# A change to a kernel

A Trainium2 kernel in raw Bass. Each change is traced through the code before it is run; then its result is given, and at the end why.

## The inputs

From the reference program:

~~~python
kernel_name = 'mk_xattn_ffn_d2_seqx_r4_66c015'
~~~

The reference program's inputs, by name, type and shape:

~~~text
x: float32 [2, 1024, 256]
ctx_768: float32 [2, 77, 192]
mask_BxS_bf1: bool [2, 1024]
mask_BxS2_bf1: bool [2, 77]
L0_xattn_Wq: float32 [256, 256]
L0_xattn_bq: float32 [256]
L0_xattn_Wkv: float32 [512, 192]
L0_xattn_bkv: float32 [512]
L0_xattn_Wo: float32 [256, 256]
L0_xattn_bo: float32 [256]
L0_ffn_Wg: float32 [8, 256]
L0_ffn_W1: float32 [8, 1024, 256]
L0_ffn_b1: float32 [8, 1024]
L0_ffn_Wo: float32 [256, 512]
L0_ffn_bo: float32 [256]
L1_xattn_Wq: float32 [256, 128]
L1_xattn_Wk: float32 [192, 128]
L1_xattn_Wv: float32 [192, 256]
L1_xattn_W_film_in: float32 [256, 512]
L1_xattn_b_film_in: float32 [512]
L1_xattn_W_film_out: float32 [256, 512]
L1_xattn_b_film_out: float32 [512]
L1_xattn_g_norm_in: float32 [256]
L1_xattn_b_norm_in: float32 [256]
L1_xattn_g_norm_out: float32 [256]
L1_xattn_b_norm_out: float32 [256]
L1_xattn_g_ffn: float32 [256]
L1_xattn_b_ffn: float32 [256]
L1_xattn_W1: float32 [256, 1024]
L1_xattn_b1: float32 [1024]
L1_xattn_W2: float32 [1024, 256]
L1_xattn_b2: float32 [256]
L1_xattn_log_dt: float32 [256]
L1_xattn_A_re: float32 [256, 64]
L1_xattn_A_im: float32 [256, 64]
L1_xattn_C_re: float32 [256, 64]
L1_xattn_C_im: float32 [256, 64]
L1_xattn_D_skip: float32 [256]
L1_xattn_mod_gate: float32 []
L1_ffn_w_gate: float32 [256, 8]
L1_ffn_w_expert: float32 [256, 256]
L1_ffn_b_expert: float32 [256]
~~~

## The kernel

This version passes the check below. Parts that the changes do not touch are left out, as marked.

~~~python
import math
from contextlib import ExitStack
import concourse.bass as bass
from concourse import mybir
P = 128
NB, L, D = 2, 1024, 256
NT, TB = NB * L // P, L // P
KD = D // P
BLK = 512
NBLK = NB * L // BLK
S2, DC = 77, 192
CC = DC // 2
H0, DH0 = 16, 16
HG = 8
GW = HG * S2
BW = GW // 2
NCH = 5
NE, HID0 = 8, 512
# ... lines 19 to 25 left out
NSEL = 2
ST = (NSEL * NB * L + NE * (P - 1)) // P
FLOOR = -0.5 + 1.0 / 512
# ... lines 29 to 33 left out
HG_BANK = ((2, 3, 4, 5), (2, 3, 0, 1))
S_ORDER = ((0, 0), (1, 0), (2, 1), (3, 1), (0, 1), (1, 1), (2, 0), (3, 0))
ARENA = 37144
SCAT = 4
# ... lines 38 to 43 stand in the diff
BF16 = mybir.dt.bfloat16
I32, U32 = mybir.dt.int32, mybir.dt.uint32
U8 = mybir.dt.uint8
ALU = mybir.AluOpType
ACT = mybir.ActivationFunctionType
AX = mybir.AxisListType.X
# ... lines 50 to 53 left out
    def done(self, ins):
        self.n += 1
        ins.then_inc(self.sem, 1)
    def settle(self):
        self.eng.wait_ge(self.sem, self.n)
def build(nc, d, out, last="F"):
    ctx = ExitStack()
    with ctx:
        def sb(name, shape, dt=F32):
            return ctx.enter_context(nc.sbuf_tensor(name, shape, dt))
        def sem(name):
            return ctx.enter_context(nc.semaphore(name))
        stages = "ABCDEF"[:"ABCDEF".index(last) + 1]
        ps = ctx.enter_context(nc.psum_tensor("ps", [P, 8, BLK], F32))
        X = sb("X", [P, NT, D])
# ... lines 69 to 74 stand in the diff
        ramps = sb("ramps", [P, 2, R])
        trir = sb("trir", [P, P])
        halfpi = sb("halfpi", [P, 1])
        wq0, wo0 = sb("wq0", [P, KD, D]), sb("wo0", [P, KD, D])
        wk0, wv0 = sb("wk0", [CC, 2, D]), sb("wv0", [CC, 2, D])
        bias0 = sb("bias0", [P, 3, KD])
        ctxT = sb("ctxT", [CC, 2, NB * S2])
        wg0, wof = sb("wg0", [P, KD, NE]), sb("wof", [P, 4, D])
        wq1, wk1, wv1 = sb("wq1", [P, D]), sb("wk1", [CC, 2, P]), sb("wv1", [CC, 2, D])
        b1 = sb("b1", [P, HID1 // P])
        gb_ffn = sb("gb_ffn", [P, 2, KD])
        wx = sb("wx", [P, KD, D + NE])
        rows = sb("rows", [P, 9, D])
        BO0, BOF, GNI, BNI, GNO, BNO, B2, DSKIP, BEXP = range(9)
        mgate = sb("mgate", [P, 1])
        b1p = sb("b1p", [P, HID1 // P])
        tmask8, vmask8 = sb("tmask8", [P, NT], U8), sb("vmask8", [P, NB, S2], U8)
        bstat = sb("bstat", [P, TB + 2, 6])
        mv = sb("mv", [P, 3 * TB, 2])
        rstd = sb("rstd", [P, 3 * TB])
        arena = sb("arena", [P, ARENA])
        class Region:
            def __init__(self, at=0):
                self.at = at
            def take(self, *dims):
                n = math.prod(dims)
                v = arena[:, self.at:self.at + n]
                self.at += n
                assert self.at <= ARENA, self.at
                names = "abcd"[:len(dims)]
                if len(dims) > 1:
                    kw = {c: k for c, k in zip(names, dims)}
                    v = v.rearrange(f"p ({' '.join(names)}) -> p {' '.join(names)}", **kw)
                return v
        ra = Region()
        kblk, vblk = ra.take(2, NB, GW), ra.take(2, NB, GW)
        vwo = ra.take(NB, 2 * NCH, D)
        zA, zTA, qT = ra.take(TB, D), ra.take(KD, L), ra.take(2, L)
        Pb, PT = ra.take(4, GW), ra.take(2, NCH * P)
        kvT = ra.take(2, 2, NB * S2)
        mxA, smA = ra.take(4, HG), ra.take(4, HG)
        w1all = Region(ARENA - KD * NE * 2 * HID0).take(KD, NE, 2 * HID0)
        assert ra.at <= ARENA - KD * NE * 2 * HID0
        rb = Region()
        rb.take(8 * KW * R)
        rkern = Region()
        Pr, Pi, Qr, Qi = (rkern.take(KW, R) for _ in range(4))
        tk = [rkern.take(KW * R) for _ in range(4)]
        assert rkern.at == rb.at
        KT = rb.take(R, NS)
        zB = Region(2 * NB * GW).take(NT, D)
        assert TB * D <= 2 * NB * GW and (2 * NB * GW + NT * D) <= rkern.at
        zTB = rb.take(2, KD, BLK)
        xg, xTg = rb.take(2, D), rb.take(2, KD, P)
        sig, gt, bof = rb.take(2, HID0), rb.take(2, HID0), rb.take(2, D)
        rt = [rb.take(NT, NE) for _ in range(12)]
        r1 = [rb.take(NT) for _ in range(8)]
        r8 = [rb.take(NE) for _ in range(6)]
        pos = rb.take(NSEL, NT)
# ... lines 134 to 148 stand in the diff
        onerow = sb("onerow", [1, P], BF16)
        iota, pcol = sb("iota", [P, P]), sb("pcol", [P, 1])
        rk = Region()
# ... lines 152 to 154 left out
        keep_k = rk.at
        kp = sb("kp", [P, 20, P])
# ... lines 157 to 161 left out
        rc = Region(keep_k)
        U, XIN = rc.take(NT, D), rc.take(NT, D)
        AT, VW = rc.take(NT * P), rc.take(NB, 2, 2 * D)
        keep_c = rc.at
        uT = rc.take(2, KD, P)
        wqk = rc.take(KD, NB, SW)
        filmS = Region(rc.at).take(2, 2 * D)
# ... lines 169 to 179 left out
        keep_kl = rc.at
        wfilm = Region(keep_kl).take(KD, 2, 2 * D)
        FX = Region(keep_kl).take(16, P)
        XS0 = Region(keep_kl + 2048).take(4, 2, 2, D)
        yg = [Region(at).take(NSEL, 4, HID0) for at in (0, keep_k + NT * D, keep_kl + 2048, 0)]
        G, GT = Region(keep_kl + 2048 + 4096).take(2, HID0), Region(keep_k + 12 * D).take(2, 4, P)
        SD = Region(keep_kl - (L // P) * D).take(2, 2, 2 * D)
        rd = Region(keep_c)
        YF0, FI = rd.take(4, 4, D), rd.take(16, P)
        assert rd.at <= keep_kl - (L // P) * D
        XS1 = Region(keep_k + NT * D).take(4, 2, 2, D)
        YF1 = Region(keep_kl + 2048).take(4, 4, D)
        Hs = Region(keep_kl + 2048 + 4096).take(2, BLK)
        re_ = Region(keep_kl - (L // P) * D)
        xnE, xT = re_.take(4, D), re_.take(KD, BLK)
        hT = Region(keep_c).take(HID1 // P, BLK)
        rw = Region(keep_k - 4 * L)
        w1, w2 = rw.take(KD, HID1), rw.take(HID1 // P, D)
        rf = Region(keep_k + NT * D)
        zF, zTF = rf.take(2, 4, D), rf.take(KD, BLK)
        rf = Region()
        yF = rf.take(NT, D)
        lg, oh, r16 = rf.take(NT, NE), rf.take(NT, NE), rf.take(6, NT)
        assert rf.at <= keep_k - 4 * L
        fs = Region(keep_kl).take(8, NT, NE)
        scr_z = nc.dram_tensor("scr_z", [NT * P, D], F32, kind="Internal").ap()
        scr_g = nc.dram_tensor("scr_g", [(NSEL * NT + ST) * P, HID0], F32, kind="Internal").ap()
        scr_k = nc.dram_tensor("scr_k", [L, D], F32, kind="Internal").ap()
        names = """x_in0 x_in1 consts_in wA_in wB_in wC_in wE_in rows_in kparam_in dft_in
# ... lines 209 to 216 stand in the diff
            top_neg top_full exC ex_sum weighted xn_ready film_sb attn_ready AT_ps AT_sb film_ps xin_ready maskC vw_zero bfilm_in
            dfx_in sd_ready xf_ps xf_sb yf_ready inv_ps hs_sb unfolded fo_ps xt_ready
            lnE_stats lnE_rstd zE_ready xTE_ps xTE_sb b1p_ps b1p_sb hE_ps hE_sb oE_ps oE_read
# ... lines 220 to 225 left out
        def prow(name):
            return d[name].rearrange("(o d) -> o d", o=1).broadcast_to([P, D])
# ... lines 228 to 235 left out
        def ln_stats(v, own, src, n, at, signal, bs=0):
# ... lines 237 to 239 left out
            for j in range(n):
                ins = v.bn_aggr(mv[:, at + j, :], bstat[:, bs + j, :])
            ins.then_inc(s[signal], 1)
        def ln_rstd(p, own, n, at, stats, count, signal):
            p.wait_ge(s[stats], count)
            own.done(p.tensor_scalar(rstd[:, at:at + n], mv[:, at:at + n, 1], EPS, None, ALU.add))
            own.settle()
            p.tensor_tensor(rstd[:, at:at + n], rstd[:, at:at + n], neghalf[:, 0:n], ALU.pow).then_inc(s[signal], 1)
# ... lines 248 to 255 left out
        def bank(i, n=BLK):
            return ps[:, i, 0:n]
        @block.sync
        def _(sp):
# ... lines 260 to 272 left out
            sp.wait_ge(s["b1_zero"], 1)
# ... lines 274 to 296 left out
            sp.wait_ge(s["b1r_ready"], 3)
# ... lines 298 to 304 left out
            if "B" in stages:
                for i in range(NBLK):
                    sp.wait_ge(s["zB_ready"], 4 * i + 4)
                    sp.dma_start(scr_z.rearrange("(t p) n -> p t n", p=P)[:, 4 * i:4 * i + 4, :], zB[:, 4 * i:4 * i + 4, :])\
                        .then_inc(s["z_out"], 16)
                stage_end("sync", sp)
            if "C" in stages:
                for i in range(2):
                    sp.wait_ge(s[f"gs{i}"], 16 * ((ST + 1 - i) // 2))
# ... lines 314 to 355 left out
        def _(pe):
            def mm(o, l, r, first, final):
                return pe.matmul(o, l, r, start=first, stop=final)
# ... lines 359 to 381 left out
            for b in range(NB):
# ... lines 383 to 408 left out
                for step in range(NU + 3):
                    if step < NU:
# ... lines 411 to 413 left out
                        for c in range(2):
                            ins = mm(ps[:, 2 * (u % 2) + c, 0:BW], qT[:, g, t * P:(t + 1) * P],
                                     kblk[:, g, b, c * BW:(c + 1) * BW], True, True)
                        ins.then_inc(s["scores_ready"], 1)
                    if 0 <= step - 2 < NU:
# ... lines 419 to 422 left out
                        for c in range(NCH):
                            m = min(P, GW - c * P)
                            ins = pe.transpose(ps[0:m, 4 + c // 4, (c % 4) * P:(c % 4) * P + P],
                                               Pb[:, u % 4, c * P:c * P + m], ident[:])
                        ins.then_inc(s["pt_ps"], 1)
                    if 0 <= step - 3 < NU:
# ... lines 429 to 433 left out
                        for c in range(NCH):
                            m = min(P, GW - c * P)
                            ins = mm(ps[:, 6 + T % 2, 0:D], PT[0:m, u % 2, c * P:(c + 1) * P], vwo[0:m, b, g * NCH + c, :],
                                     g == 0 and c == 0, g == 1 and c == NCH - 1)
                        ins.then_inc(s["oA_ps"], 1)
# ... lines 439 to 445 stand in the diff
                            if n >= 2:
                                pe.wait_ge(s["zTB_sb"], n - 1)
# ... lines 448 to 478 stand in the diff
                def turn_x(u):
                    pe.wait_ge(s[f"gx{u % 2}"], 16 * (u // 2 + 1))
                    if u >= 2:
                        pe.wait_ge(s["xTg_sb"], u - 1)
                    for k in range(KD):
                        ins = pe.transpose(ps[:, 5 + u % 2, k * P:(k + 1) * P],
                                           xg[:, u % 2, k * P:(k + 1) * P], ident[:])
# ... lines 486 to 488 left out
                for st in range(ST + 2):
                    if st < ST:
# ... lines 491 to 495 left out
                        for half in range(2):
                            cols = slice(half * HID0, (half + 1) * HID0)
                            o = bank(2 * (u % 2) + half)
                            mm(o, picked[:, u:u + 1].broadcast_to([BROWS, P]), b1r[:, cols], True, False)
                            for k in range(KD):
                                ins = mm(o, xTg[:, u % 2, k, :],
                                         w1all[:, k, bass.ds(e, 1), cols].rearrange("p o n -> p (o n)"), False, k == KD - 1)
                        ins.then_inc(s["h_ps"], 1)
                        if u + 2 < ST:
# ... lines 505 to 519 left out
            if "C" in stages:
# ... lines 521 to 578 left out
                for step in range(NT + 1):
# ... lines 580 to 583 left out
                    if step >= 1:
# ... lines 585 to 588 left out
                        pe.transpose(ps[0:S2, 4, 0:P], a77[:, n % 2, :], ident[:]).then_inc(s["AT_ps"], 1)
# ... lines 590 to 725 left out
            if "F" in stages:
# ... lines 727 to 730 left out
                ohf = oh.rearrange("p t e -> p (t e)")
# ... lines 732 to 734 left out
                mm(bank(5, NT * NE), ones[:], ohf, True, True).then_inc(s["cum_ps"], 1)
        @block.scalar
        def _(a):
            own = Steps(a, s["own_a"])
            def copy(o, i):
                return a.activation(o, i, ACT.Copy)
# ... lines 741 to 746 left out
            for b in range(NB):
# ... lines 748 to 752 left out
                for h in range(2):
                    for g in range(2):
                        n = (b * 2 + h) * 2 + g
                        a.wait_ge(s["qT_ps"], n + 1)
                        a.activation(qT[:, g, h * BLK:(h + 1) * BLK], bank(6 + n % 2), ACT.Identity,
                                     bias=bias0[:, 0, g:g + 1]).then_inc(s["qT_sb"], 1)
                if b == 0:
                    for vb in range(NB):
                        for g in range(2):
                            for c in range(NCH):
                                n, m = (vb * 2 + g) * NCH + c, min(P, GW - c * P)
                                a.wait_ge(s["vwo_ps"], n + 1)
                                copy(vwo[0:m, vb, g * NCH + c, :], ps[0:m, 4 + n % 4, 0:D]).then_inc(s["vwo_sb"], 1)
                NU = 2 * TB
                for step in range(NU + 2):
                    if step < NU:
                        u = b * NU + step
                        a.wait_ge(s["scores_read"], u + 1)
                        a.activation(Pb[:, u % 4, :], Pb[:, u % 4, :], ACT.Exp, scale=1.0 / math.sqrt(DH0))\
                            .then_inc(s["probs_exp"], 1)
                    if step >= 2:
# ... lines 774 to 777 left out
                        last_rows = GW - 4 * P
                        own.done(copy(PT[:, u % 2, 0:4 * P], bank(4)))
                        copy(PT[0:last_rows, u % 2, 4 * P:5 * P], ps[0:last_rows, 5, 0:P]).then_inc(s["pt_sb"], 1)
            stage_end("scalar", a)
# ... lines 782 to 803 stand in the diff
                        a.wait_ge(s["h_ps"], u - 1)
                    copy(xTg[:, u % 2, :, :].rearrange("p k c -> p (k c)"), ps[:, 5 + u % 2, 0:D])\
                        .then_inc(s["xTg_sb"], 1)
# ... lines 807 to 816 left out
                for st in range(ST + 2):
                    if st < ST:
# ... lines 819 to 822 left out
                        a.activation(sig[:, u % 2, :], bank(2 * (u % 2) + 1), ACT.Sigmoid).then_inc(s["sig_ready"], 1)
                        if u + 2 < ST:
# ... lines 825 to 839 left out
                    if 0 <= c < KCH and part == 3:
                        a.wait_ge(s["kv_arg"], 2 * c + 2)
                        for mag in (Pr, Qr):
                            a.activation(mag, mag, ACT.Exp).then_inc(s["mag_ready"], 1)
                stage_end("scalar", a)
            if "C" in stages:
                a.wait_ge(s["prepC_ps"], 1)
                copy(k1T[:, :], bank(0, NB * S2)).then_inc(s["prepC_sb"], 1)
                for g in range(2):
                    a.wait_ge(s["prepC_ps"], 2 + g)
                    copy(vT1[:, g, :], bank(1 + g, NB * S2)).then_inc(s["prepC_sb"], 1)
                for b in range(NB):
                    for g in range(2):
                        a.wait_ge(s["prepC_ps"], 4 + 2 * b + g)
                        copy(wqk[:, g, b, :], bank(4 + 2 * b + g, SW)).then_inc(s["prepC_sb"], 1)
                for T in range(NT):
# ... lines 856 to 858 left out
                    copy(GT[:, T % 2, :, :].rearrange("p f c -> p (f c)"), bank(4 + T % 2)).then_inc(s["sumT_sb"], 1)
                def put_uT(n):
# ... lines 861 to 863 left out
                    copy(uT[:, n % 2, :, :].rearrange("p k c -> p (k c)"), ps[:, n % 2, 0:D]).then_inc(s["uT_sb"], 1)
# ... lines 865 to 868 left out
                def put_spectrum(i):
                    a.wait_ge(s["xf_ps"], i + 1)
                    copy(XS0[:, i // 2, i % 2, :, :].rearrange("p j n -> p (j n)"), bank(5)).then_inc(s["xf_sb"], 1)
# ... lines 872 to 874 left out
                for n in range(NT + 1):
# ... lines 876 to 895 left out
                    if n:
# ... lines 897 to 900 left out
                        copy(AT[0:S2, T * P:(T + 1) * P], ps[0:S2, 4, 0:P]).then_inc(s["AT_sb"], 1)
                        if T < TB:
                            a.wait_ge(s["ks_ps"], T + 1)
                            copy((KS0r, KS0i)[T // 4][:, T % 4, :], ps[:, 5, 0:D]).then_inc(s["ks_sb"], 1)
# ... lines 905 to 909 left out
                        copy(filmS[:, T % 2, :], bank(6 + T % 2)).then_inc(s["film_sb"], 1)
                put_spectrum(7)
                stage_end("scalar", a)
            if "D" in stages:
                a.wait_ge(s["sd_ready"], 4)
                for i, (m, ri) in enumerate(S_ORDER):
                    a.wait_ge(s["xf_ps"], 8 + i + 1)
                    copy(XS1[:, m, ri, :, :].rearrange("p j n -> p (j n)"), bank(i % 4)).then_inc(s["xf_sb"], 1)
                def put_H(b):
                    for q in range(2):
# ... lines 920 to 922 left out
                        copy(Hs[:, q, :], bank(HG_BANK[b][2 * q])).then_inc(s["hs_sb"], 1)
                put_H(0)
            if "E" in stages:
# ... lines 926 to 940 left out
                for i in range(NBLK):
# ... lines 942 to 953 left out
                    if i + 1 < NBLK:
                        put_xT(i + 1)
            if "F" in stages:
                put_zTF(NBLK - 2)
                put_zTF(NBLK - 1)
                a.wait_ge(s["lgF"], 1)
                a.activation(fs[:, 1], fs[:, 0], ACT.Exp).then_inc(s["lgF_exp"], 1)
        @block.gpsimd
        def _(p):
# ... lines 963 to 965 left out
                p.wait_ge(s["xbE"], n + 1)
                p.tensor_tensor(X[:, n, :], X[:, n, :], oE[:, n % 2, :], ALU.add).then_inc(s["xE_done"], 1)
            p.memset(b1s[0], 0.0).then_inc(s["b1_zero"], 1)
            own.done(p.memset(neghalf[:], -0.5))
            own.done(p.memset(negone[:], -1.0))
            own.done(p.memset(ones[:], 1.0))
            own.done(p.memset(onerow[:], 1.0))
            own.done(p.memset(halfpi[:], math.pi / 2))
            own.settle()
            def front_A(b):
                ln_rstd(p, own, TB, 0, "lnA_stats", b + 1, "lnA_rstd")
            def bias_A(T):
# ... lines 978 to 980 left out
            for b in range(NB):
                p.wait_ge(s["zA_ready"], (b + 1) * TB)
                for st in range(2 * TB):
                    if b == 0 and st == 8:
                        front_A(1)
                    if b == 1 and st == 8 and "B" in stages:
                        ln_rstd(p, own, TB, 0, "lnB_stats", 1, "lnB_rstd")
# ... lines 988 to 991 left out
                    pv = Pb[:, u % 4, :].rearrange("p (h k) -> p h k", h=HG)
                    p.tensor_tensor(pv, pv, smA[:, u % 4, :].unsqueeze(2).broadcast_to([P, HG, S2]), ALU.mult)\
                        .then_inc(s["probs_norm"], 1)
# ... lines 995 to 1008 stand in the diff
                    if st < ST:
                        if st >= 2:
                            p.wait_ge(s["xTg_ps"], st - 1)
                        p.indirect_dma_start(xg[:, st % 2, :], None, scr_z,
                                             bass.IndirectOffsetOnAxis(ap=idsU[:, st:st + 1], axis=0))\
                            .then_inc(s[f"gx{st % 2}"], 16)
                    if st >= SCAT:
                        u = st - SCAT
                        p.wait_ge(s["g_ready"], u + 1)
                        p.indirect_dma_start(scr_g, bass.IndirectOffsetOnAxis(ap=destU[:, u:u + 1], axis=0),
                                             gt[:, u % 2, :], None).then_inc(s[f"gs{u % 2}"], 16)
# ... lines 1020 to 1025 stand in the diff
                    c, part = (st - KOFF) // KPARTS, (st - KOFF) % KPARTS
                    if 0 <= c < KCH and part == 5:
                        p.wait_ge(s["kp_par"], 1)
                        if c:
                            p.wait_ge(s["k_ps"], 2 * c)
                        for i, dst in enumerate((Pr, Qr)):
                            p.tensor_tensor(dst.rearrange("p (j c) r -> p j c r", j=2), chan(6, c),
                                            ramps[:, i, :].unsqueeze(1).unsqueeze(1).broadcast_to([P, 2, 16, R]), ALU.mult)\
# ... lines 1034 to 1121 left out
        def _(v):
            own = Steps(v, s["own_v"])
            def tt(o, x, y, op):
                own.done(v.tensor_tensor(o, x, y, op))
            def ts(o, x, c1, c2, op0, op1=ALU.bypass):
                own.done(v.tensor_scalar(o, x, c1, c2, op0, op1) if c2 is not None else v.tensor_scalar(o, x, c1, None, op0))
            def stt(o, x, c, y, op0, op1):
                return v.scalar_tensor_tensor(out=o, in0=x, scalar=c, in1=y, op0=op0, op1=op1)
            def bc(x, n):
                return x.unsqueeze(2).broadcast_to([x.shape[0], x.shape[1], n])
            def earlier_tiles(a, b, totals):
                own.done(v.memset(a, 0.0))
                own.settle()
                own.done(v.tensor_copy(a[:, 1:NT, :], totals[:, 0:NT - 1, :]))
                own.settle()
                shift = 1
                while shift < NT:
                    own.done(v.tensor_copy(b[:, 0:shift, :], a[:, 0:shift, :]))
                    tt(b[:, shift:NT, :], a[:, shift:NT, :], a[:, 0:NT - shift, :], ALU.add)
                    own.settle()
                    a, b, shift = b, a, 2 * shift
                return a
# ... lines 1144 to 1165 left out
            def split_bias(i):
                v.wait_ge(s["b1_in"], 48)
# ... lines 1168 to 1171 left out
                v.tensor_copy(b1r[part, :], x[part, :]).then_inc(s["b1r_ready"], 1)
                v.wait_ge(s["b1r_ready"], i + 1)
                if i < 2:
                    tt(rest[part, :], x[part, :], b1r[part, :], ALU.subtract)
                    own.settle()
            def front_B(b):
                ln_stats(v, own, lambda j: X[:, b * TB + j, :], TB, TB * b, "lnB_stats")
                v.wait_ge(s["lnB_rstd"], b + 1)
                for t in range(TB):
                    n = b * TB + t
                    normalise(v, zB[:, n, :], X[:, n, :], n).then_inc(s["zB_ready"], 1)
            front_A(0)
            v.wait_ge(s["consts_in"], 16 * 9)
            for i in range(2):
                for g in range(2):
                    v.wait_ge(s["kv_sb"], 2 * i + g + 1)
                    for b in range(NB):
                        v.tensor_tensor((kblk, vblk)[i][:, g, b, :].rearrange("p (h k) -> p h k", h=HG),
                                        kvT[:, i, g, b * S2:(b + 1) * S2].unsqueeze(1).broadcast_to([P, HG, S2]),
                                        bc(mask16[:], S2), ALU.mult).then_inc(s["kblk_ready"], 1)
            for b in range(NB):
                NU = 2 * TB
                for step in range(NU + 4):
# ... lines 1195 to 1201 left out
                    elif "B" in stages:
                        norm_within(step, lambda j: X[:, j, :], lambda j: zB[:, j, :], "zB_ready",
                                    "lnB_stats", ("lnB_rstd", 1), ("vwo_ps", 4 * NCH))
                    if step < NU:
# ... lines 1206 to 1208 left out
                        own.done(v.tensor_reduce(mxA[:, u % 4, :].rearrange("p (c h) -> p c h", c=2), sv, AX, ALU.max))
# ... lines 1210 to 1212 left out
                        v.tensor_tensor(Pb[:, u % 4, :].rearrange("p (c h k) -> p c h k", c=2, h=4), sv,
                                        mxA[:, u % 4, :].rearrange("p (c h) -> p c h", c=2).unsqueeze(3)
                                        .broadcast_to([P, 2, 4, S2]), ALU.subtract).then_inc(s["scores_read"], 1)
                    if 1 <= step <= NU:
                        u = b * NU + step - 1
                        v.wait_ge(s["probs_exp"], u + 1)
                        own.done(v.tensor_reduce(smA[:, u % 4, :], Pb[:, u % 4, :].rearrange("p (h k) -> p h k", h=HG), AX, ALU.add))
# ... lines 1220 to 1223 left out
                        v.wait_ge(s["oA_ps"], 2 * T + 2)
                        v.wait_ge(s["xbA"], T + 1)
                        v.tensor_tensor(X[:, T, :], X[:, T, :], ps[:, 6 + T % 2, 0:D], ALU.add).then_inc(s["xA_done"], 1)
# ... lines 1227 to 1233 stand in the diff
                    own.done(v.tensor_reduce(o, x, AX, kind))
                    own.settle()
                def tts(o, x, y, kind):
                    tt(o, x, y, kind)
                    own.settle()
# ... lines 1239 to 1327 stand in the diff
                    own.settle()
                    tt(o, o, r, ALU.subtract)
                    own.settle()
                    return stt(r, o, -1.0, o, ALU.mult, ALU.max)
# ... lines 1332 to 1337 left out
                def op(o, x, y, kind):
                    tt(q(o), q(x), q(y), kind)
                    own.settle()
                def turns(o, r, x):
                    ts(r, x, ROUND, -ROUND, ALU.add, ALU.add)
                    own.settle()
                    tt(o, x, r, ALU.subtract)
                    own.settle()
                def coefficients():
# ... lines 1347 to 1350 left out
                    ts(q(13), q(13), 1 / (2 * math.pi), None, ALU.mult)
                    own.settle()
                    turns(q(TURN), q(14), q(13))
                    stt(q(ABS), q(TURN), -1.0, q(TURN), ALU.mult, ALU.max).then_inc(s["kp_par"], 1)
# ... lines 1355 to 1389 left out
                for st in range(ST + 2):
                    if st < ST:
# ... lines 1392 to 1395 left out
                        v.tensor_tensor(gt[:, u % 2, :], bank(2 * (u % 2)), sig[:, u % 2, :], ALU.mult).then_inc(s["g_ready"], 1)
# ... lines 1397 to 1429 left out
            if "C" in stages:
# ... lines 1431 to 1437 left out
                for b in range(NB):
                    v.tensor_tensor(kb1[:, b, :].rearrange("p (h k) -> p h k", h=H1),
                                    k1T[:, b * S2:(b + 1) * S2].unsqueeze(1).broadcast_to([P, H1, S2]),
                                    bc(mask32[:], S2), ALU.mult).then_inc(s["prepC_v"], 1)
# ... lines 1442 to 1463 left out
                def film_rows():
# ... lines 1465 to 1470 left out
                    for b in range(NB):
                        for io in range(2):
# ... lines 1473 to 1483 left out
                            v.nop().then_inc(s["prepC_v"], 1)
# ... lines 1485 to 1505 left out
                for step in range(NT + 1):
# ... lines 1507 to 1515 left out
                    for r in range(TOPK // 8):
                        if n < NT:
                            cur = S if r == 0 else Rr
                            before = own.n
                            for h in range(H1):
                                if r:
                                    v.wait_ge(own.sem, before - H1 + h + 1)
                                own.done(v.max(top[:, par, h, 8 * r:8 * r + 8], hv(cur)[:, h, :]))
                            for h in range(H1):
                                v.wait_ge(own.sem, before + h + 1)
# ... lines 1526 to 1530 left out
                    if n < NT:
                        v.nop().then_inc(s["top_full"], 1)
                    if 2 <= step <= 9:
                        m = step - 2
                        v.wait_ge(s["ks_sb"], m + 1)
                        v.tensor_tensor((KSCr, KSCi)[m // 4][:, m % 4, :], ps[:, 5, D:2 * D], (KS0r, KS0i)[m // 4][:, m % 4, :],
                                        (ALU.add, ALU.subtract)[m % 4 // 2]).then_inc(s["ks_done"], 1)
# ... lines 1538 to 1553 left out
            if "D" in stages:
# ... lines 1555 to 1595 left out
                def second_block_end(b, r):
# ... lines 1597 to 1604 left out
                    v.tensor_tensor(Z, Z, tmpD[:, 1], (ALU.subtract, ALU.add)[r]).then_inc(s["yf_ready"], 1)
# ... lines 1606 to 1719 left out
            if "F" in stages:
# ... lines 1721 to 1729 left out
                v.tensor_tensor(fs[:, 0], lg, bc(r16[:, 0, :], NE), ALU.subtract).then_inc(s["lgF"], 1)
# ... lines 1731 to 1736 left out
                v.tensor_tensor(oh, oh, bc(r16[:, 1, :], NE), ALU.is_equal).then_inc(s["oh_ready"], 1)
# ... lines 1738 to 1742 left out
                before = earlier_tiles(fs[:, 2], fs[:, 3], bank(5, NT * NE).rearrange("p (t e) -> p t e", e=NE))
# ... lines 1744 to 1751 left out
                for T in range(NT):
                    stt(X[:, T, :], yF[:, T, :], r16[:, 5, T:T + 1], X[:, T, :], ALU.mult, ALU.add).then_inc(s["xF_ready"], 1)
# ... lines 1754 to 1757 left out
def host_inputs(inp):
# ... lines 1759 to 1774 left out
    fwd = np.concatenate([np.cos(ang), -np.sin(ang)], 1)
    fwd[:, N // 2] = 1.0 - 2.0 * (np.arange(N // 2) % 2)
    o["c_dftf"] = fwd.astype(np.float32)
    def half_step(t, m, ri):
        freq = 4 * p[None, :].astype(np.int64) + FREQ[m]
        a = np.pi * (((2 * t[:, None].astype(np.int64) + 1) * freq) % (2 * N)) / N
        w = (np.cos(a), -np.sin(a))[ri]
# ... lines 1782 to 1785 left out
    o["c_dftx"] = np.concatenate([half_step(ts_[k], m, ri) for ri in range(2) for m in range(4) for k in range(2)], 1)\
        .astype(np.float32)
    weight = np.full((4, 2, P), 2.0 / N)
    weight[0, :, 0] /= 2
    o["c_dfti"] = np.concatenate([half_step(ts_[q], m, ri).T * weight[m, ri][:, None]
                                  for q in range(2) for m in range(4) for ri in range(2)], 1).astype(np.float32)
# ... lines 1792 to 1794 left out
    def columns(*v):
        return np.concatenate([x.reshape(-1, P) for x in v]).T
    o["bias0"] = columns(A["L0_xattn_bq"], bkv[:, 0].reshape(D), bkv[:, 1].reshape(D))
    o["ctxT"] = A["ctx_768"].reshape(NB * S2, DC).T
    o["wq0"], o["wo0"] = A["L0_xattn_Wq"].T, A["L0_xattn_Wo"].T
    o["wg0"], o["wof"] = A["L0_ffn_Wg"].T, A["L0_ffn_Wo"].T
    o["w1t"] = A["L0_ffn_W1"].transpose(0, 2, 1)
    o["b1e"] = A["L0_ffn_b1"]
# ... lines 1803 to 1809 stand in the diff
        o["L1_xattn_" + n] = A["L1_xattn_" + n]
    o["b_film"] = np.concatenate([A["L1_xattn_b_film_in"], A["L1_xattn_b_film_out"]])[None]
    o["L0_xattn_bo"], o["L0_ffn_bo"], o["L1_ffn_b_expert"] = A["L0_xattn_bo"], A["L0_ffn_bo"], A["L1_ffn_b_expert"]
    o["gb_ffn"] = columns(A["L1_xattn_g_ffn"], A["L1_xattn_b_ffn"])
    o["b1"] = columns(A["L1_xattn_b1"])
    o["wx"] = np.concatenate([A["L1_ffn_w_expert"], A["L1_ffn_w_gate"]], 1)
# ... lines 1816 to 1818 left out
    o["text_mask"] = mirrored(A["mask_BxS_bf1"]).view(np.uint8).reshape(NT, P).T
    o["vision_mask"] = A["mask_BxS2_bf1"].view(np.uint8)
    return {k: np.ascontiguousarray(x) for k, x in o.items()}
# ... lines 1822 to 1832 left out
~~~

## The check

Each version is built for the chip and then run in the instruction-level simulator with its race detector on. The run must end, and the outputs must be finite and agree with the reference within bounds. A version can fail by a data race, a semaphore race, a deadlock, NaN or inf, wrong values, a read of memory that it has not written, or a refusal by the build. The simulator fills memory that was never written with NaN and refuses most reads of bytes that still belong to an earlier tile.

## Change 1, to the kernel above

~~~diff
--- before.py
+++ after.py
@@ -38,6 +38,7 @@
 BROWS = 2 * 32 + NE
 HUGE = 1.0e30
 TAKEN = -3.0e38
+LOW_POOL = (3, 5, 7)
 ROUND = 1.5 * 2.0 ** 23
 EPS = 1e-5
 F32 = mybir.dt.float32
@@ -69,6 +70,7 @@
         ident = sb("ident", [P, P])
         ones = sb("ones", [P, P])
         tri = sb("tri", [P, P])
+        trib, onesb = sb("trib", [P, P], BF16), sb("onesb", [P, P], BF16)
         neghalf, negone = sb("neghalf", [P, 8]), sb("negone", [P, H1])
         mask16, mask32 = sb("mask16", [P, HG]), sb("mask32", [P, H1])
         desc8 = sb("desc8", [P, 4, NE])
@@ -134,15 +136,19 @@
         phi, plo = rb.take(NSEL, NT), rb.take(NSEL, NT)
         ends8, te = rb.take(ST, NE), rb.take(ST)
         idw = [rb.take(ST) for _ in range(4)]
-        hieq = rb.take(2, 4, ST)
+        oh2, both = rb.take(NSEL, NT, NE), rb.take(NSEL, NT, NE)
+        tri8, m88, idcol = rb.take(NE, NE), rb.take(NE, NE), rb.take(NSEL * NT)
+        ohb = rb.take(NT * NE // 2).bitcast(BF16).rearrange("p (t e) -> p t e", e=NE)
+        cnt8 = rb.take(NE // 2).bitcast(BF16)
+        hival = Region().take(NSEL * NT, ST)
+        low_at = [NSEL * NT * ST] + [rkern.at - BLK * (3 - i) for i in range(3)] + [rkern.at + BLK * i for i in range(4)]
+        lowhot = [Region(at).take(4, P) for at in low_at]
+        assert low_at[0] + BLK <= 2 * NB * GW and low_at[1] >= 2 * NB * GW + NT * D
         assert rb.at <= ARENA - KD * NE * 2 * HID0
         cw = sb("cw", [P, NSEL + 1, NT])
         idsU, destU = sb("idsU", [P, ST], U32), sb("destU", [P, ST], U32)
         slotid = sb("slotid", [P, ST])
         teI = sb("teI", [P, ST], I32)
-        lowhot = wq0[:].rearrange("p k n -> p (k n)").bitcast(BF16).rearrange("p (a b c) -> p a b c", a=2, b=4)
-        hihot = wo0[:].rearrange("p k n -> p (k n)").bitcast(BF16)[:, 0:16 * ST]\
-            .rearrange("p (a b c d) -> p a b c d", a=2, b=4, c=2)
         b1r = sb("b1r", [BROWS, 2 * HID0], BF16)
         picked = sb("picked", [BROWS, ST], BF16)
         erow = sb("erow", [BROWS, 1])
@@ -209,8 +215,8 @@
             own_v own_p own_a stage_end
             lnA_stats lnA_rstd zA_ready zTA_ps zTA_sb qT_ps qT_sb kv_ps kv_sb kblk_ready vwo_ps vwo_sb
             scores_ready scores_read probs_exp probs_sum probs_norm pt_ps pt_sb oA_ps xA_done xbA
-            lnB_stats lnB_rstd zB_ready zTB_ps zTB_sb lgT_ps lgT_sb lgB_ps lgB_exp0 lgB_exp ohB_ready cntB_ps
-            hieq_ready low_ready hi_ready table_ps route_ready w1all_in b1_zero b1_in b1r_ready z_out
+            lnB_stats lnB_rstd zB_ready zTB_ps zTB_sb lgT_ps lgB_step lgB_exp cntB_ps
+            pos_ready low_ready lowp_ready hi_ready cw_ready table_ps route_ready w1all_in b1_zero b1_in b1r_ready z_out
             gx0 gx1 xTg_ps xTg_sb h_ps sig_ready g_ready gs0 gs1 sum_ready sumT_ps sumT_sb oB_ps gy0 gy1 xB_done
             kp_exp kp_par kv_arg mag_ready k_trig k_sin k_used k_ps k_sb k_out k_in w2_in wfilm_in ks_ps ks_sb ks_done
             lnC_stats lnC_rstd u_ready uT_ps uT_sb lnU_rstd prepC_ps prepC_sb prepC_v sC_ps sC_read
@@ -439,7 +445,7 @@
             stage_end("tensor", pe)
             if "B" in stages:
                 pe.wait_ge(s["wB_in"], 64)
-                for i in range(NBLK + 2):
+                for i in range(NBLK + 1):
                     if i < NBLK:
                         for n in range(4 * i, 4 * i + 4):
                             pe.wait_ge(s["zB_ready"], n + 1)
@@ -448,31 +454,30 @@
                             for k in range(KD):
                                 ins = pe.transpose(ps[:, n % 2, k * P:(k + 1) * P], zB[:, n, k * P:(k + 1) * P], ident[:])
                             ins.then_inc(s["zTB_ps"], 1)
-                    if 1 <= i <= NBLK:
-                        pe.wait_ge(s["zTB_sb"], 4 * i)
-                        if i >= 2:
-                            pe.wait_ge(s["lgT_sb"], i - 1)
-                        for k in range(KD):
-                            ins = mm(ps[0:NE, 3, :], wg0[:, k, :], zTB[:, (i - 1) % 2, k, :], k == 0, k == KD - 1)
+                    if i:
+                        for n in range(4 * i - 4, 4 * i):
+                            pe.wait_ge(s["zTB_sb"], n + 1)
+                            for k in range(KD):
+                                ins = mm(ps[:, 2, n * NE:(n + 1) * NE], zTB[:, (i - 1) % 2, k, n % 4 * P:(n % 4 + 1) * P],
+                                         wg0[:, k, :], k == 0, k == KD - 1)
                         ins.then_inc(s["lgT_ps"], 1)
-                    if i >= 2:
-                        pe.wait_ge(s["lgT_sb"], i - 1)
-                        for t in range(4):
-                            n = 4 * (i - 2) + t
-                            ins = pe.transpose(ps[:, 2, n * NE:(n + 1) * NE], sig[0:NE, i % 2, t * P:(t + 1) * P],
-                                               ident[0:NE, 0:NE])
-                        ins.then_inc(s["lgB_ps"], 1)
-                pe.wait_ge(s["ohB_ready"], 1)
-                ohf = rt[7].rearrange("p t e -> p (t e)")
-                mm(bank(4, NT * NE), tri[:], ohf, True, True)
-                mm(bank(5, NT * NE), ones[:], ohf, True, True).then_inc(s["cntB_ps"], 1)
+                pe.wait_ge(s["lgB_step"], 2)
+                mm(bank(5, NE), onesb[:], cnt8, True, True).then_inc(s["cntB_ps"], 1)
+                cum = bank(4, NT * NE).rearrange("p (t e) -> p t e", e=NE)
+                mm(cum, trib[:], ohb, True, False)
+                for t in range(NT - 1):
+                    ins = mm(cum[:, t + 1:NT, :], onesb[:], ohb[:, t:t + 1, :].broadcast_to([P, NT - 1 - t, NE]), False, t == NT - 2)
+                ins.then_inc(s["cntB_ps"], 1)
                 for i in range(NSEL * NT // 4):
-                    pe.wait_ge(s["low_ready"], i + 1)
                     pe.wait_ge(s["hi_ready"], i + 1)
+                    if i in LOW_POOL:
+                        pe.wait_ge(s["lowp_ready"], LOW_POOL.index(i) + 1)
+                    else:
+                        pe.wait_ge(s["low_ready"], i + 1 - sum(k < i for k in LOW_POOL))
                     for j in range(4):
-                        ins = mm(bank(6, 2 * ST), lowhot[:, i % 2, j, :], hihot[:, i % 2, j, :, :].rearrange("p a b -> p (a b)"),
+                        ins = mm(bank(6, ST), lowhot[i][:, j, :], hival[:, 4 * i + j, :],
                                  i + j == 0, i == NSEL * NT // 4 - 1 and j == 3)
-                    ins.then_inc(s["table_ps"], 1)
+                ins.then_inc(s["table_ps"], 1)
                 pe.wait_ge(s["route_ready"], 1)
                 pe.wait_ge(s["w1all_in"], 16 * NE)
                 pe.wait_ge(s["b1r_ready"], 3)
@@ -782,22 +787,16 @@
             if "B" in stages:
                 a.wait_ge(s["kparam_in"], 16 * 6)
                 a.activation(kp[:, 5, :], kp[:, 4, :], ACT.Exp).then_inc(s["kp_exp"], 1)
-                for i in range(NBLK + 1):
-                    if i < NBLK:
-                        for t in range(4):
-                            n = 4 * i + t
-                            a.wait_ge(s["zTB_ps"], n + 1)
-                            if i >= 2 and t == 0:
-                                a.wait_ge(s["lgT_ps"], i - 1)
-                            copy(zTB[:, i % 2, :, t * P:(t + 1) * P], ps[:, n % 2, 0:D].rearrange("p (k c) -> p k c", k=KD))\
-                                .then_inc(s["zTB_sb"], 1)
-                    if i >= 1:
-                        a.wait_ge(s["lgT_ps"], i)
-                        if i >= 3:
-                            a.wait_ge(s["lgB_ps"], i - 2)
-                        copy(sig[0:NE, (i - 1) % 2, :], ps[0:NE, 3, :]).then_inc(s["lgT_sb"], 1)
-                a.wait_ge(s["lgB_exp0"], 1)
+                for n in range(NT):
+                    i, t = n // 4, n % 4
+                    a.wait_ge(s["zTB_ps"], n + 1)
+                    if i >= 2 and t == 0:
+                        a.wait_ge(s["lgT_ps"], i - 1)
+                    copy(zTB[:, i % 2, :, t * P:(t + 1) * P], ps[:, n % 2, 0:D].rearrange("p (k c) -> p k c", k=KD))\
+                        .then_inc(s["zTB_sb"], 1)
+                a.wait_ge(s["lgB_step"], 3)
                 a.activation(rt[1], rt[0], ACT.Exp).then_inc(s["lgB_exp"], 1)
+                a.activation(r1[3], r1[2], ACT.Exp).then_inc(s["lgB_exp"], 1)
                 def put_x(u):
                     a.wait_ge(s["xTg_ps"], u + 1)
                     if u >= 2:
@@ -995,14 +994,13 @@
             stage_end("gpsimd", p)
             if "B" in stages:
                 ln_rstd(p, own, TB, TB, "lnB_stats", 2, "lnB_rstd")
-                for i in range(NSEL * NT // 4):
-                    number = iota[:, 4 * i + 1:4 * i + 5].unsqueeze(2).broadcast_to([P, 4, ST])
-                    p.wait_ge(s["hieq_ready"], i + 1)
-                    if i >= 2:
-                        p.wait_ge(s["table_ps"], i - 1)
-                    own.done(p.tensor_tensor(hihot[:, i % 2, :, 0, :], hieq[:, i % 2], number, ALU.mult))
-                    p.tensor_scalar(hihot[:, i % 2, :, 1, :], hieq[:, i % 2], pcol[:, 0:1], None, ALU.mult)\
-                        .then_inc(s["hi_ready"], 1)
+                p.wait_ge(s["pos_ready"], 1)
+                for i in LOW_POOL:
+                    for j in range(4):
+                        c = 4 * i + j
+                        ins = p.tensor_scalar(lowhot[i][:, j, :], iota[:], plo.rearrange("p k t -> p (k t)")[:, c:c + 1], None,
+                                              ALU.is_equal)
+                    ins.then_inc(s["lowp_ready"], 1)
                 p.wait_ge(s["route_ready"], 1)
                 p.wait_ge(s["z_out"], 16 * NBLK)
                 for st in range(ST + SCAT):
@@ -1020,6 +1018,8 @@
                     if st >= SCAT and st % 2 == 0 and st < SCAT + 2 * NT:
                         T = (st - SCAT) // 2
                         own.settle()
+                        if T == 0:
+                            p.wait_ge(s["cw_ready"], 1)
                         own.done(p.tensor_scalar(bof[:, T % 2, :], rows[:, BOF, :], cw[:, NSEL, T:T + 1], None, ALU.mult))
                         own.settle()
                         own.done(p.tensor_tensor(X[:, T, :], X[:, T, :], bof[:, T % 2, :], ALU.add))
@@ -1227,7 +1227,11 @@
             stage_end("vector", v)
             if "B" in stages:
                 front_B(1)
-                v.wait_ge(s["lgB_ps"], NBLK)
+                tt(tri8, iota[:, 0:NE].unsqueeze(1).broadcast_to([P, NE, NE]), bc(iota[:, 0:NE], NE), ALU.is_le)
+                ts(idcol, iota[:, 0:NSEL * NT], float(P), 1.0, ALU.mult, ALU.add)
+                own.settle()
+                ts(idcol, idcol, pcol[:, 0:1], None, ALU.add)
+                v.wait_ge(s["lgT_ps"], NBLK)
                 lgp = bank(2, NT * NE).rearrange("p (t e) -> p t e", e=NE)
                 desc16 = desc8[:, 0, :].unsqueeze(1).broadcast_to([P, NT, NE])
                 def red(o, x, kind):
@@ -1239,89 +1243,86 @@
                 def recip(o, x):
                     own.done(v.reciprocal(o, x))
                     own.settle()
-                red(r1[0], lgp, ALU.max)
-                v.tensor_tensor(rt[0], lgp, bc(r1[0], NE), ALU.subtract).then_inc(s["lgB_exp0"], 1)
-                v.wait_ge(s["lgB_exp"], 1)
-                red(r1[1], rt[1], ALU.add)
-                recip(r1[2], r1[1])
-                tts(rt[2], rt[1], bc(r1[2], NE), ALU.mult)
-                for r in range(2):
-                    red(r1[3 + r], rt[2], ALU.max)
-                    tts(rt[3], rt[2], bc(r1[3 + r], NE), ALU.is_equal)
+                top1, top2 = r1[0], r1[1]
+                for r, logits, best in ((0, lgp, top1), (1, rt[2], top2)):
+                    red(best, logits, ALU.max)
+                    tts(rt[3], logits, bc(best, NE), ALU.is_equal)
                     tts(rt[3], rt[3], desc16, ALU.mult)
                     red(r1[5], rt[3], ALU.max)
-                    tts(rt[4 + r], rt[3], bc(r1[5], NE), ALU.is_equal)
+                    tts(oh2[:, r], rt[3], bc(r1[5], NE), ALU.is_equal)
                     if r == 0:
-                        own.done(stt(rt[2], rt[4], -2.0, rt[2], ALU.mult, ALU.add))
+                        own.done(stt(rt[2], oh2[:, 0], -HUGE, lgp, ALU.mult, ALU.add))
                         own.settle()
-                v.tensor_tensor(rt[7], rt[4], rt[5], ALU.add).then_inc(s["ohB_ready"], 1)
-                tts(r1[6], r1[3], r1[4], ALU.add)
-                ts(r1[6], r1[6], 1e-9, None, ALU.add)
-                own.settle()
-                recip(r1[7], r1[6])
-                for k in range(NSEL):
-                    tt(cw[:, k, :], r1[3 + k], r1[7], ALU.mult)
-                own.settle()
-                tt(cw[:, NSEL, :], cw[:, 0, :], cw[:, 1, :], ALU.add)
+                v.tensor_tensor(ohb, oh2[:, 0], oh2[:, 1], ALU.add).then_inc(s["lgB_step"], 1)
+                v.wait_ge(s["lgB_step"], 1)
+                v.tensor_reduce(cnt8, ohb.rearrange("p t e -> p e t"), AX, ALU.add).then_inc(s["lgB_step"], 1)
+                tt(r1[2], top2, top1, ALU.subtract)
+                own.settle()
+                v.tensor_tensor(rt[0], lgp, bc(top1, NE), ALU.subtract).then_inc(s["lgB_step"], 1)
                 v.wait_ge(s["cntB_ps"], 1)
-                tot = bank(5, NT * NE).rearrange("p (t e) -> p t e", e=NE)
-                before = earlier_tiles(rt[8], rt[9], tot)
-                tts(r8[0], before[:, NT - 1, :], tot[:, NT - 1, :], ALU.add)
-                tts(rt[10], before, bank(4, NT * NE).rearrange("p (t e) -> p t e", e=NE), ALU.add)
-                tts(rt[10], rt[10], rt[7], ALU.subtract)
-                ts(r8[1], r8[0], 1.0 / P, (P - 1.0) / P + FLOOR, ALU.mult, ALU.add)
-                own.settle()
-                ts(r8[1], r8[1], ROUND, -ROUND, ALU.add, ALU.add)
-                own.settle()
-                a_, c_, shift = r8[1], r8[2], 1
-                while shift < NE:
-                    own.done(v.tensor_copy(c_[:, 0:shift], a_[:, 0:shift]))
-                    tts(c_[:, shift:NE], a_[:, shift:NE], a_[:, 0:NE - shift], ALU.add)
-                    a_, c_, shift = c_, (r8[3] if c_ is r8[2] else r8[2]), 2 * shift
-                end = a_
-                tts(r8[4], end, r8[1], ALU.subtract)
-                ts(r8[4], r8[4], float(P), None, ALU.mult)
-                own.settle()
-                tts(rt[10], rt[10], r8[4].unsqueeze(1).broadcast_to([P, NT, NE]), ALU.add)
-                for k in range(NSEL):
-                    tts(rt[11], rt[10], rt[4 + k], ALU.mult)
-                    red(pos[:, k, :], rt[11], ALU.add)
+                pad, end, start = r8[0], r8[1], r8[2]
+                ts(pad, bank(5, NE), 1.0 / P, (P - 1.0) / P + FLOOR, ALU.mult, ALU.add)
+                own.settle()
+                ts(pad, pad, ROUND, -ROUND, ALU.add, ALU.add)
+                own.settle()
+                tts(m88, tri8, pad.unsqueeze(1).broadcast_to([P, NE, NE]), ALU.mult)
+                red(end, m88, ALU.add)
+                tts(start, end, pad, ALU.subtract)
+                ts(start, start, float(P), -1.0, ALU.mult, ALU.add)
+                own.settle()
+                v.wait_ge(s["cntB_ps"], 2)
+                tts(rt[10], bank(4, NT * NE).rearrange("p (t e) -> p t e", e=NE),
+                    start.unsqueeze(1).broadcast_to([P, NT, NE]), ALU.add)
+                tts(both, oh2, rt[10].unsqueeze(1).broadcast_to([P, NSEL, NT, NE]), ALU.mult)
+                red(pos, both, ALU.add)
                 ts(phi, pos, 1.0 / P, FLOOR, ALU.mult, ALU.add)
                 own.settle()
                 ts(phi, phi, ROUND, -ROUND, ALU.add, ALU.add)
                 own.settle()
-                own.done(stt(plo, phi, -float(P), pos, ALU.mult, ALU.add))
-                own.settle()
+                v.scalar_tensor_tensor(out=plo, in0=phi, scalar=-float(P), in1=pos, op0=ALU.mult, op1=ALU.add)\
+                    .then_inc(s["pos_ready"], 1)
+                v.wait_ge(s["pos_ready"], 1)
+                hicol, locol = (x.rearrange("p k t -> p (k t)") for x in (phi, plo))
                 for i in range(NSEL * NT // 4):
-                    if i >= 2:
-                        v.wait_ge(s["table_ps"], i - 1)
-                    ph = bc(phi.rearrange("p k t -> p (k t)")[:, 4 * i:4 * i + 4], ST)
-                    v.tensor_tensor(hieq[:, i % 2], iota[:, 0:ST].unsqueeze(1).broadcast_to([P, 4, ST]), ph, ALU.is_equal)\
-                        .then_inc(s["hieq_ready"], 1)
-                    pl = plo.rearrange("p k t -> p (k t)")[:, 4 * i:4 * i + 4]
-                    v.tensor_tensor(lowhot[:, i % 2, :, :], iota[:].unsqueeze(1).broadcast_to([P, 4, P]), bc(pl, P),
-                                    ALU.is_equal).then_inc(s["low_ready"], 1)
+                    for c in range(4 * i, 4 * i + 4):
+                        ins = v.tensor_scalar(hival[:, c, :], iota[:, 0:ST], hicol[:, c:c + 1], idcol[:, c:c + 1],
+                                              ALU.is_equal, ALU.mult)
+                    ins.then_inc(s["hi_ready"], 1)
+                    if i not in LOW_POOL:
+                        v.tensor_tensor(lowhot[i], iota[:].unsqueeze(1).broadcast_to([P, 4, P]),
+                                        bc(locol[:, 4 * i:4 * i + 4], P), ALU.is_equal).then_inc(s["low_ready"], 1)
                 tts(ends8, end.unsqueeze(1).broadcast_to([P, ST, NE]), bc(iota[:, 0:ST], NE), ALU.is_le)
                 red(te, ends8, ALU.add)
                 ts(te, te, NE - 1.0, None, ALU.min)
                 own.settle()
                 own.done(v.tensor_copy(teI[:], te))
                 ts(picked[:], te[0:BROWS, :], erow[:, 0:1], None, ALU.is_equal)
-                v.wait_ge(s["table_ps"], NSEL * NT // 4)
-                hi, lo = ps[:, 6, 0:ST], ps[:, 6, ST:2 * ST]
-                ts(idw[0], lo, -float(P), None, ALU.add)
-                own.settle()
-                own.done(stt(idw[1], hi, float(P), idw[0], ALU.mult, ALU.add))
-                own.done(stt(idw[2], hi, 0.0, slotid[:], ALU.is_equal, ALU.mult))
-                ts(idw[3], hi, NT + 0.5, -float(NT * P), ALU.is_ge, ALU.mult)
-                own.settle()
-                tt(idw[2], idw[2], idw[1], ALU.add)
-                tt(idw[3], idw[3], idw[1], ALU.add)
-                own.settle()
-                own.done(v.tensor_copy(destU[:], idw[2]))
-                ts(idw[3], idw[3], 0.0, None, ALU.max)
-                own.settle()
-                v.tensor_copy(idsU[:], idw[3]).then_inc(s["route_ready"], 1)
+                v.wait_ge(s["table_ps"], 1)
+                tab = bank(6, ST)
+                own.done(stt(idw[2], tab, 0.0, slotid[:], ALU.is_equal, ALU.mult))
+                ts(idw[3], tab, NT * P + 0.5, -float(NT * P), ALU.is_ge, ALU.mult)
+                own.settle()
+                own.done(stt(idw[0], tab, -1.0, idw[2], ALU.add, ALU.add))
+                own.done(stt(idw[1], tab, -1.0, idw[3], ALU.add, ALU.add))
+                own.settle()
+                own.done(v.tensor_copy(destU[:], idw[0]))
+                ts(idsU[:], idw[1], 0.0, None, ALU.max)
+                own.settle()
+                v.nop().then_inc(s["route_ready"], 1)
+                v.wait_ge(s["lgB_exp"], 2)
+                red(r1[4], rt[1], ALU.add)
+                recip(r1[5], r1[4])
+                tts(r1[6], r1[3], r1[5], ALU.mult)
+                tts(r1[7], r1[5], r1[6], ALU.add)
+                ts(r1[7], r1[7], 1e-9, None, ALU.add)
+                own.settle()
+                recip(r1[7], r1[7])
+                tt(cw[:, 0, :], r1[5], r1[7], ALU.mult)
+                tt(cw[:, 1, :], r1[6], r1[7], ALU.mult)
+                own.settle()
+                tt(cw[:, NSEL, :], cw[:, 0, :], cw[:, 1, :], ALU.add)
+                own.settle()
+                v.nop().then_inc(s["cw_ready"], 1)
                 v.wait_ge(s["z_out"], 16 * NBLK)
                 def turns4(o, r):
                     ts(r, o, ROUND, -ROUND, ALU.add, ALU.add)
@@ -1803,7 +1804,7 @@
     o["c_erow"] = np.where(p[:BROWS] % 32 < NE, p[:BROWS] % 32, -1).astype(np.float32)[:, None]
     o["c_iota"] = np.tile(np.arange(P, dtype=np.float32), (P, 1))
     o["c_pcol"] = np.arange(P, dtype=np.float32)[:, None]
-    o["c_slot"] = ((NSEL * NT + 1 + np.arange(ST)[None, :]) * P + p[:, None]).astype(np.float32)
+    o["c_slot"] = ((NSEL * NT + np.arange(ST)[None, :]) * P + p[:, None] + 1).astype(np.float32)
     o["wq1"] = A["L1_xattn_Wq"].T
     for n in ("Wk", "Wv", "W_film_in", "W_film_out", "W1", "W2", "b2", "D_skip", "g_norm_in", "b_norm_in",
               "g_norm_out", "b_norm_out", "log_dt"):
~~~

### Trace

1. The diff, in order.
 - Constants: `LOW_POOL = (3, 5, 7)`.
 - SBUF: new bf16 tensors `trib` and `onesb`, each [128,128].
 - Arena: `hieq` goes. `oh2`, `both`, `tri8`, `m88`, `idcol`, `ohb`, `cnt8`, `hival` and eight `lowhot` blocks come. The aliases over `wq0`/`wo0` go.
 - Semaphores: `lgT_sb`, `lgB_ps`, `lgB_exp0`, `ohB_ready` and `hieq_ready` go. `lgB_step`, `pos_ready`, `lowp_ready` and `cw_ready` come.
 - TensorE: logits go straight into bank 2, counts into banks 4 and 5, the table into bank 6.
 - ScalarE: zTB copies in a flat loop, then two Exp.
 - GpSimd: builds lowhot 3, 5 and 7, and waits on `cw_ready` at T == 0.
 - VectorE: routing is rewritten.
 - Host: `c_slot` becomes one higher within a table that now carries id+1.

2. Arena places. GW = 616, so 2·NB·GW = 2464. ST = (4096 + 1016)//128 = 39. `hival` takes 32·39 = 1248 floats at 0..1248, and `lowhot[0]` takes 1248..1760, below 2464. zB covers 2464..6560. `lowhot[1..3]` end at `rkern.at`, and an assert holds them above 6560. Could the z_out DMA still be reading under them? It reads zB only, and that assert closes the overlap. `lowhot[4..7]` lie from `rkern.at`, over KT and possibly zTB. VectorE writes its blocks after `v.wait_ge(s["lgT_ps"], NBLK)`, when TensorE has finished with zTB, and GpSimd writes after `pos_ready`, which is later still.

3. The new small tiles total 256+256+64+64+32+64+4 = 740 floats against 312 for `hieq`. The exact base depends on left-out constants, and the printed assert on `rb.at` guards it. `tri8` and `idcol` are written before the `lgT_ps` wait, where PT or Pb of stage A may lie. Can TensorE still read those? VectorE has already passed `v.wait_ge(s["oA_ps"], 2 * T + 2)` for T = 15, which covers the last PT matmul and the transposes before it. Closed.

4. zTB ring. For i = 2, t = 0, ScalarE waits `lgT_ps` >= 1, and TensorE posts that in its iteration i = 1 after reading block 0 from slot 0. In TensorE's iteration 2, n = 10 needs `zTB_sb` >= 9, and ScalarE can supply it because `lgT_ps` is 1. For i = 3 the wait is 2, posted in iteration 2. Iteration 4 only reads block 3 and posts 4, which VectorE awaits as NBLK. No cycle.

5. Bank 2 logits. Each n runs k = 0 with start and k = 1 without. The Trainium skill (PSUM page) says `first_mm` clears bits over the whole bank but not data. The next group's start clears bits after the previous group has ended, so finished columns keep their values. Sound.

6. Bank 4. `mm(cum, trib[:], ohb, True, False)` sets all 128 columns, and fifteen further matmuls add `ohb[:, t]` to tiles t+1..15. For t = 0 the rhs is a broadcast over 15 tiles, output 120 columns. For t = 14 it is 1 tile, 8 columns, with stop. Nothing else starts in bank 4 between them. `cntB_ps` goes 1 (bank 5), then 2 (bank 4), both from TensorE in order, and VectorE waits 1 and then 2.

7. Who writes each operand of these matmuls? `ohb`: `v.tensor_tensor(ohb, ...).then_inc(s["lgB_step"], 1)`. `cnt8`: the reduce that makes `lgB_step` 2, which TensorE awaits. Those are covered.
 `onesb`: its printed occurrences are the declaration `trib, onesb = sb("trib", [P, P], BF16), sb("onesb", [P, P], BF16)` and the TensorE reads. The GpSimd start block has `p.memset(neghalf[:], ...)`, `negone`, `ones`, `onerow` and `halfpi`, and no `onesb`. The diff adds no memset there.

8. Could a left-out line fill them? Both names are created by this diff, so an unchanged line could not name them in the passing version. No added line writes either, copies `tri[:]` into `trib`, or adds a host input or DMA for them. They are separate allocations, not arena views, so no alias writes those bytes under another name. TensorE therefore reads 128×128 unwritten bf16 elements as the stationary operand, first in `mm(bank(5, NE), onesb[:], cnt8, True, True)` and then `trib` in bank 4. This happens on every schedule.

9. Consequence. The unwritten bytes are NaN in the simulator. The counts in bank 5 have no meaning, so `pad`, `end`, `start`, `pos`, `phi` and `plo` and the row ids built from them have none either.

10. Remaining places. `hi_ready` goes 1..8 from VectorE. `low_ready` is posted for i = 0, 1, 2, 4, 6 and TensorE waits i + 1 minus the pool blocks before it: for i = 4 that is 4, for i = 6 it is 5. `lowp_ready` 1..3 matches blocks 3, 5 and 7. `lgB_exp` is 2 before VectorE's sums, and `lgB_step` 3 comes after `r1[2]` has settled. `cw_ready` precedes the first read of `cw[:, NSEL, T]` on GpSimd, and its posting depends on nothing GpSimd does later. These close.

11. Table arithmetic. `idcol` = 128·c + p + 1. The token id is tab − 1, less 2048 where tab >= 2048.5. An empty slot gives tab = 0 and dest = slotid − 1, matching the host's +1. `idsU` clamps −1 to 0. Sound.

12. The reduce `v.tensor_reduce(cnt8, ...)` adds into a bf16 output. Counts are at most 16 per partition, exact in bf16. Whether the builder objects depends on left-out context lines, and the Trainium skill does not say, so this stays a lesser possibility of refusal.

13. Weighing: semaphores, slots and accumulation groups hold. The certain fault is the read of `onesb` and `trib`, which no instruction fills. The forecast is a failure by reading memory never written, met at the bank 5 count matmul.

Verdict before the run: it reads memory that it has not written, or goes out of bounds (chance of passing: 3 in 100).

### Result

The version was refused by the build.

~~~text
ValueError: Not accumulating in float32! This might be a precision bug. Fix or silence `with nc.allow_low_precision(reason=...):`
  line 1831, in kernel: build(nc, d, out)
  line 1121, in build: @block.vector
  line 1258, in _: v.tensor_reduce(cnt8, ohb.rearrange("p t e -> p e t"), AX, ALU.add).then_inc(s["lgB_step"], 1)
~~~

## Trying a fix

Step 12 names it: line 1258, `v.tensor_reduce(cnt8, ...)`, adds into bf16, hence "Not accumulating in float32!". The sum must land in fp32 and then be copied to `cnt8`. Steps 7 and 8 found a second fault behind the refusal: `onesb` and `trib` need writers.

~~~diff
--- before.py
+++ after.py
@@ -969,4 +969,5 @@
             own.done(p.memset(negone[:], -1.0))
             own.done(p.memset(ones[:], 1.0))
+            own.done(p.memset(onesb[:], 1.0))
             own.done(p.memset(onerow[:], 1.0))
             own.done(p.memset(halfpi[:], math.pi / 2))
@@ -1229,4 +1230,5 @@
                 front_B(1)
                 tt(tri8, iota[:, 0:NE].unsqueeze(1).broadcast_to([P, NE, NE]), bc(iota[:, 0:NE], NE), ALU.is_le)
+                ts(trib[:], iota[:], pcol[:, 0:1], None, ALU.is_ge)
                 ts(idcol, iota[:, 0:NSEL * NT], float(P), 1.0, ALU.mult, ALU.add)
                 own.settle()
@@ -1256,5 +1258,6 @@
                 v.tensor_tensor(ohb, oh2[:, 0], oh2[:, 1], ALU.add).then_inc(s["lgB_step"], 1)
                 v.wait_ge(s["lgB_step"], 1)
-                v.tensor_reduce(cnt8, ohb.rearrange("p t e -> p e t"), AX, ALU.add).then_inc(s["lgB_step"], 1)
+                red(r8[3], ohb.rearrange("p t e -> p e t"), ALU.add)
+                v.tensor_copy(cnt8, r8[3]).then_inc(s["lgB_step"], 1)
                 tt(r1[2], top2, top1, ALU.subtract)
                 own.settle()
~~~

`r8[3]` is free fp32 scratch, and counts up to 16 copy exactly to bf16. `trib` is 1 where column >= partition, the inclusive count that the -1 in `start` expects; it settles before `lgB_step`. The `onesb` memset settles on GpSimd before `lnB_rstd`, which VectorE awaits. `lgB_step` still reaches 3. The main risks are left-out loads of `iota` and `pcol`, which `idcol` needs equally early, and arena overlaps or build refusals that the first error hid. A pass is more likely than not. Chance of passing: 70 in 100.

The patched version passed the check.

The run confirms that the build accepts a reduction into `r8[3]` with a copy to `cnt8`, and that all patched lines together pass the check; the patched version was not run on a chip. The patch cures the fault for the check and gives up only the direct bf16 reduction, which adds one copy and one settle on VectorE, beside the writers of `onesb` and `trib`. The writers of `onesb` and `trib` were not tested alone. No other printed add reduction writes bf16.

## Why change 1 failed

The deciding rule comes from the message: the builder refuses an add reduction whose output is not float32, unless the kernel silences it with `nc.allow_low_precision(reason=...)`. It judges the dtype while the instruction is created, before any simulation, so small exact counts do not help. Before the change, the counts came from TensorE into PSUM, and the printed routing reductions went to float32 tiles, so nothing there met the rule.

On a chip. The build refuses this version, so no program exists and nothing reaches a chip.

The trace in hindsight. Step 12 reached the deciding line and then set it aside as "a lesser possibility of refusal", resting on left-out context lines. The added lines themselves show an add reduction into `BF16`, and the check counts a refusal by the build as a failure. Step 13 then forecast the unwritten read as the failure, although a build refusal comes before any simulated read.

Steps 7 and 8 found a real omission: nothing printed writes `onesb` or `trib`. The patched version adds a writer for each, so it does not have that fault. No run shows how the failing version would have fared on it.

Step 1's "one higher" is false if read against the old `c_slot`: moving the 1 out of the product with `P` makes each entry 127 lower. It is one higher only than the destination row, as step 11 uses it.

To carry over. When a change gives an add reduction an output that is not float32, such as the bf16 one here, check for an enclosing `nc.allow_low_precision` before weighing any runtime fault, because without one the build refuses the dtype even where the sums are small exact integers.
